# A change to a kernel

A Trainium2 kernel in Tile for eight cores. Each change is traced through the code before it is run; then its result is given, and at the end why.

## The inputs

From the reference program:

~~~python
kernel_name = 'mk_adaln_d2_jaxref_r8_0ebbdf'
~~~

The reference program's inputs, by name, type and shape, before any split over the cores:

~~~text
L0_attn_x: bfloat16 [8, 512, 128]
L0_attn_w_qkv: bfloat16 [384, 128]
L0_attn_w_out: bfloat16 [128, 128]
L0_attn_b_out: bfloat16 [128]
L0_ffn_gate_w: bfloat16 [8, 128]
L0_ffn_w1: bfloat16 [8, 128, 352]
L0_ffn_w2: bfloat16 [8, 352, 128]
L0_ffn_w3: bfloat16 [8, 128, 352]
L0_ffn_sw1: bfloat16 [128, 192]
L0_ffn_sw2: bfloat16 [192, 128]
L0_ffn_sw3: bfloat16 [128, 192]
L0_c: bfloat16 [8, 128]
L0_wmod: bfloat16 [128, 768]
L1_attn_wq_lat: bfloat16 [128, 32]
L1_attn_wk_lat: bfloat16 [128, 32]
L1_attn_wv_lat: bfloat16 [128, 32]
L1_attn_wq_heads: bfloat16 [32, 128]
L1_attn_wk_heads: bfloat16 [32, 128]
L1_attn_wv_heads: bfloat16 [32, 128]
L1_attn_w_proj: bfloat16 [128, 128]
L1_attn_b_proj: bfloat16 [128]
L1_ffn_Wr: bfloat16 [128, 8]
L1_ffn_W1: bfloat16 [8, 128, 128]
L1_ffn_W2: bfloat16 [8, 128, 128]
L1_c: bfloat16 [8, 128]
L1_wmod: bfloat16 [128, 768]
~~~

## The kernel

This version passes the check below. Parts that the changes do not touch are left out, as marked.

~~~python
import concourse.bass as bass
import concourse.tile as tile
from concourse import mybir
BF = mybir.dt.bfloat16
F32 = mybir.dt.float32
FR = mybir.dt.float32r
U32 = mybir.dt.uint32
I32 = mybir.dt.int32
AF = mybir.ActivationFunctionType
ALU = mybir.AluOpType
AX = mybir.AxisListType
ENG = mybir.EngineType
# ... lines 13 to 21 left out
def kernel(tc: tile.TileContext, ins: dict, outs: list) -> None:
    nc = tc.nc
    out = outs[0]
    V, S, P, G = nc.vector, nc.scalar, nc.tensor, nc.gpsimd
    with (
        tc.sbuf_pool(name="w", bufs=1) as wp,
        tc.sbuf_pool(name="a", bufs=2) as ap_,
        tc.psum_pool(name="ps", bufs=2) as pp,
        nc.allow_low_precision("bf16 matmul operands"),
        nc.allow_non_contiguous_dma("small parameter loads"),
    ):
        made = {}
        def W(name, shape, dt=BF):
            if name not in made:
                made[name] = wp.tile(shape, dt, name=name)
            return made[name]
        def T(name, shape, dt=BF, bufs=2):
            return ap_.tile(shape, dt, name=name, tag=name, bufs=bufs)
        def PS(name="m", shape=(128, 512), dt=F32):
            return pp.tile(list(shape), dt, name=name, tag=name, bufs={"m": 2, "s": 3}[name])
        def big():
            return PS("s", (128, 1024))
        x0 = W("x0", [128, 4, 128])
# ... lines 45 to 54 stand in the diff
        nc.sync.dma_start(out=wout[:], in_=ins["L0_attn_w_out"][:, :])
        brow = W("brow", [1, 2, 128])
        nc.sync.dma_start(out=brow[:, 0, :], in_=ins["L0_attn_b_out"].rearrange("(o d) -> o d", o=1))
        nc.sync.dma_start(out=brow[:, 1, :], in_=ins["L1_attn_b_proj"].rearrange("(o d) -> o d", o=1))
        gw = W("gw", [8, 128])
        nc.sync.dma_start(out=gw[:], in_=ins["L0_ffn_gate_w"][:, :])
        sw1 = W("sw1", [128, 256])
        sw3 = W("sw3", [128, 256])
        sw2 = W("sw2", [128, 2, 128])
        w1 = W("w1", [128, 8, 352])
        w3 = W("w3", [128, 8, 352])
        w2a = W("w2a", [128, 16, 128])
        w2b = W("w2b", [96, 8, 128])
        fw1 = W("fw1", [128, 8, 128])
        fw2 = W("fw2", [128, 8, 128])
        w2v = ins["L0_ffn_w2"]
        nc.sync.dma_start(out=sw2[:, 0, :], in_=ins["L0_ffn_sw2"][0:128, :])
        nc.sync.dma_start(out=sw2[0:64, 1, :], in_=ins["L0_ffn_sw2"][128:192, :])
        for c in range(2):
            nc.sync.dma_start(out=w2a[:, c * 8:c * 8 + 8, :],
                              in_=w2v[:, c * 128:c * 128 + 128, :].rearrange("e p d -> p e d"))
        nc.sync.dma_start(out=w2b[:], in_=w2v[:, 256:352, :].rearrange("e p d -> p e d"))
        nc.sync.dma_start(out=sw1[:, 0:192], in_=ins["L0_ffn_sw1"][:, :])
        nc.sync.dma_start(out=sw3[:, 0:192], in_=ins["L0_ffn_sw3"][:, :])
        nc.sync.dma_start(out=w1[:], in_=ins["L0_ffn_w1"].rearrange("e d h -> d e h"))
        nc.sync.dma_start(out=w3[:], in_=ins["L0_ffn_w3"].rearrange("e d h -> d e h"))
# ... lines 81 to 87 left out
        wr = W("wr", [128, 8])
        nc.sync.dma_start(out=wr[:], in_=ins["L1_ffn_Wr"][:, :])
        nc.sync.dma_start(out=fw1[:], in_=ins["L1_ffn_W1"].rearrange("e d f -> d e f"))
        nc.sync.dma_start(out=fw2[:], in_=ins["L1_ffn_W2"].rearrange("e f d -> f e d"))
        ident = W("ident", [128, 128])
# ... lines 93 to 96 left out
        G.affine_select(out=ident[:], in_=onesq[:], pattern=[[1, 128]], base=0,
                        channel_multiplier=-1, compare_op=ALU.is_equal, fill=0.0)
        pid_ = W("pid_", [128, 1], I32)
        G.iota(pid_[:], pattern=[[0, 1]], base=0, channel_multiplier=1)
        epsb = W("epsb", [128, 1], F32)
        V.memset(epsb[:], EPS)
        wpad = [W("wpad0", [128, 2, 16, 32], FR), W("wpad1", [128, 2, 16, 32])]
        wvT = [W("wvT0", [128, 128], FR), W("wvT1", [128, 128])]
        va = [W(f"va{i}", [128, 4, 16, 9]) for i in range(2)]
        V.memset(wpad[0][:].bitcast(F32), 0.0)
        V.tensor_copy(identf[:], ident[:])
        pcl = W("pcl", [128, 1], I32)
        rowq = W("rowq", [128, 1], F32)
        rows = W("rows", [128, 1], F32)
        rown = W("rown", [128, 1], F32)
        V.tensor_scalar(pcl[:], pid_[:], 24, None, op0=ALU.bitwise_and)
        V.tensor_scalar(rowq[:], pcl[:], 0.0, None, op0=ALU.is_equal)
# ... lines 114 to 127 stand in the diff
        G.affine_select(out=cmask[:], in_=onesq[:], pattern=[[1, 128]], base=0,
                        channel_multiplier=-1, compare_op=ALU.is_ge, fill=0.0)
        G.memset(wpad[1][:], 0.0)
        G.memset(va[1][:, :, :, 8:9], 1.0)
        G.memset(sw1[:, 192:256], 0.0)
        G.memset(sw3[:, 192:256], 0.0)
        G.memset(sw2[64:128, 1, :], 0.0)
        sc = W("sc", [128, 2])
        modc = W("modc", [128, 2, 6], F32)
        def modulation(L):
            ng = W("ng", [128, 2], F32)
            V.tensor_scalar(ng[:, L:L + 1], cc[:, L:L + 1], -1.0, 80.0, op0=ALU.mult, op1=ALU.min)
            S.activation(ng[:, L:L + 1], ng[:, L:L + 1], AF.Exp)
            V.tensor_scalar(ng[:, L:L + 1], ng[:, L:L + 1], 1.0, None, op0=ALU.add)
            V.reciprocal(ng[:, L:L + 1], ng[:, L:L + 1])
            V.tensor_tensor(sc[:, L:L + 1], ng[:, L:L + 1], cc[:, L:L + 1], op=ALU.mult)
            mps = PS()
            for i in range(6):
                P.matmul(mps[:, i:i + 1], wmod[L][:, i * 128:(i + 1) * 128], sc[:, L:L + 1], start=True, stop=True)
            V.tensor_copy(modc[:, L, :], mps[:, 0:6])
            for i in (1, 4):
                V.tensor_scalar(modc[:, L, i:i + 1], modc[:, L, i:i + 1], 1.0, None, op0=ALU.add)
        def layer_norm(xt, nt, scale, shift, hT, on_act):
            full = hT.dtype == FR
            dt = F32 if full else BF
            st = T("st", [128, 4, 6], F32)
            mv = T("mv", [128, 4, 2], F32)
            rs = T("rs", [128, 4], F32)
            for t in range(nt):
                V.bn_stats(st[:, t, :], xt[:, t, :])
                V.bn_aggr(mv[:, t, :], st[:, t, :])
            if on_act:
                S.activation(rs[:, 0:nt], mv[:, 0:nt, 1], AF.Ln, bias=epsb[:])
                S.activation(rs[:, 0:nt], rs[:, 0:nt], AF.Exp, scale=-0.5)
            else:
                ve = T("ve", [128, 4], F32)
                G.tensor_scalar(ve[:, 0:nt], mv[:, 0:nt, 1], EPS, None, op0=ALU.add)
                G.tensor_tensor(rs[:, 0:nt], ve[:, 0:nt], mhalf[:, 0:nt], op=ALU.pow)
            xh = T("xhf" if full else "xh", [128, 4 if full else 2, 128], dt, bufs=1 if full else 2)
            tp = PS("m", (128, 512), dt)
            for t in range(nt):
                V.tensor_scalar(xh[:, t, :], xt[:, t, :], mv[:, t, 0:1], rs[:, t:t + 1],
                                op0=ALU.subtract, op1=ALU.mult)
                P.transpose(tp[:, t * 128:(t + 1) * 128], xh[:, t, :], (identf if full else ident)[:])
            V.tensor_scalar(hT, tp[:, 0:nt * 128], scale, shift, op0=ALU.mult, op1=ALU.add)
        def pad(L, s, w):
            w = w.rearrange("p (h d) -> p h d", d=8)
            if s == 0:
                V.tensor_copy(wpad[L][:, 0, :, 0:16].rearrange("p h (c d) -> p h c d", c=2),
# ... lines 177 to 209 stand in the diff
                V.memset(z[:], 0.0)
                nk = 4 if L == 0 else t + 1
                for h in range(16):
                    g, j = divmod(h, 4)
                    r = slice(32 * j, 32 * j + 8)
                    s = PS()
                    P.matmul(s[:, 0:nk * 128], qk[0][r, g, t * 128:t * 128 + 128], qk[1][r, g, 0:nk * 128],
                             start=True, stop=True)
                    if L == 1:
                        V.tensor_tensor(s[:, t * 128:t * 128 + 128], s[:, t * 128:t * 128 + 128], nmaskq[:], op=ALU.add)
                    V.tensor_reduce(z[:, g, 32 * j + 8:32 * j + 9], s[:, 0:nk * 128], axis=AX.X, op=ALU.max)
                zt = PS()
                for g in range(4):
                    P.transpose(zt[:, g * 128:(g + 1) * 128], z[:, g, :], identf[:])
                d = qk[0][:, :, t * 128:t * 128 + 128]
                V.tensor_tensor(d, d, zt[:].rearrange("p (a b) -> p a b", a=4), op=ALU.add)
        def open_o(nt):
            o = PS()[:, 0:144 * nt]
# ... lines 228 to 236 stand in the diff
                        for a in range(2):
                            r = slice(64 * j0 + 32 * a, 64 * j0 + 32 * a + 32)
                            P.matmul(s[:, a * 512 + kk * 256:a * 512 + kk * 256 + 256],
                                     qk[1][r, g, kt * 128:(kt + 1) * 128], qk[0][r, g, q0 * 128:q0 * 128 + 256],
                                     start=True, stop=True)
                    p = T("p", [128, 1024], bufs=4)
                    S.activation(p[:], s[:], AF.Exp, scale=128 ** -0.5)
                    for a in range(2):
                        for t in range(2):
                            for kk in range(2):
                                c0 = a * 512 + kk * 256 + t * 128
                                P.matmul(o[:, t, 2 * pr + a, :], p[:, c0:c0 + 128], va[0][:, 2 * u + kk, 2 * pr + a, :],
                                         start=False, stop=u == 1 and kk == 1, skip_group_check=True)
                    yield
        def attn1(qk, q0, nt, o, safe):
            blocks, c = [], 0
            for kt in range(q0 + nt):
                f = max(kt, q0)
                blocks.append((kt, c, f))
                c += (q0 + nt - f) * 128
            for pr in range(8):
                g, j0 = divmod(pr, 2)
                s = big()
                for kt, c0, f in blocks:
                    w = (q0 + nt - f) * 128
                    for a in range(2):
                        r = slice(64 * j0 + 32 * a, 64 * j0 + 32 * a + 32)
                        P.matmul(s[:, a * 512 + c0:a * 512 + c0 + w], qk[1][r, g, kt * 128:(kt + 1) * 128],
                                 qk[0][r, g, f * 128:f * 128 + w], start=True, stop=True)
                def diag(x):
                    if nt == 2:
                        return x[:].rearrange("p (a b c) -> p a b c", a=2, b=2)[:, :, :, 0:128]
                    return x[:].rearrange("p (a b) -> p a b", a=2)[:, :, c - 128:c].unsqueeze(2)
                mshape = [128, 2, nt, 128]
                if safe:
                    for a in range(2):
                        dv = diag(s)[:, a]
                        V.tensor_tensor(dv, dv, nmask[:].unsqueeze(1).to_broadcast(mshape[:1] + mshape[2:]), op=ALU.add)
                p = T("p", [128, 1024], bufs=4)
                S.activation(p[:].rearrange("p (a b) -> p a b", a=2)[:, :, 0:c],
                             s[:].rearrange("p (a b) -> p a b", a=2)[:, :, 0:c], AF.Exp, scale=8 ** -0.5)
                if not safe:
                    dv = diag(p)
                    V.tensor_tensor(dv, dv, cmask[:].unsqueeze(1).unsqueeze(1).to_broadcast(mshape), op=ALU.mult)
                for a in range(2):
                    for t in range(nt):
                        bl = [b for b in blocks if b[2] <= q0 + t]
                        for i, (kt, c0, f) in enumerate(bl):
                            cc0 = a * 512 + c0 + (q0 + t - f) * 128
                            P.matmul(o[:, t, 2 * pr + a, :], p[:, cc0:cc0 + 128], va[1][:, kt, 2 * pr + a, :],
                                     start=False, stop=i == len(bl) - 1, skip_group_check=True)
                yield
        lst = W("lst", [128, 8, 16], F32)
        def project(L, o, t0, nt, wo, bo, xin, xout):
            n = nt * 128
            ls = lst[:, 4 * L + t0:4 * L + t0 + nt, :]
            V.tensor_scalar(ls, o[:, :, :, 8], 1e-37, None, op0=ALU.max)
            rc = T("rc", [128, 2, 16], F32)
            V.reciprocal(rc[:, 0:nt], ls)
            on = T("on", [128, 2, 128])
            V.tensor_tensor(on[:, 0:nt].rearrange("p t (h d) -> p t h d", d=8), o[:, :, :, 0:8],
                            rc[:, 0:nt].unsqueeze(3).to_broadcast([128, nt, 16, 8]), op=ALU.mult)
            tp = PS("m", (128, 512), BF)
            for t in range(nt):
                P.transpose(tp[:, t * 128:(t + 1) * 128], on[:, t, :], ident[:])
            oT = T("oT", [128, 256])
            V.tensor_copy(oT[:, 0:n], tp[:, 0:n])
            y = PS()
            P.matmul(y[:, 0:n], orow[:], bo[:, 0:n], start=True, stop=False, skip_group_check=True)
            for t in range(nt):
# ... lines 307 to 313 stand in the diff
            ls = T("ls", [128, 2, 8], F32)[:, 0:nt]
            V.tensor_copy(ls, lg[:, 0:nt * 8].rearrange("p (a b) -> p a b", b=8))
            v8 = T("v8", [128, 2, 8], F32)[:, 0:nt]
            ix = T("ix", [128, 2, 8], U32)[:, 0:nt]
            ex = T("ex", [128, 2, 8], F32)[:, 0:nt]
            ss = T("ss", [128, 2], F32)[:, 0:nt]
# ... lines 320 to 352 stand in the diff
                    S.activation(h3[0:rows], s[0:rows, 512:1024], AF.Copy)
                    G.tensor_tensor(gg[0:rows], sl[0:rows], h3[0:rows], op=ALU.mult)
# ... lines 355 to 421 stand in the diff
                    pass
        def weave(main, at):
            for k, _ in enumerate(main):
                for f in at.get(k, ()):
                    f()
        wos = [W(f"wos{i}", [128, 128]) for i in range(2)]
        bos = [W(f"bos{i}", [1, 2, 128]) for i in range(2)]
        gT = W("gT", [128, 8])
        gB = W("gB", [128, 4, 128], F32)
        def prep0():
            tps = PS("m", (128, 512), BF)
            for i in range(3):
                P.transpose(tps[:, i * 128:(i + 1) * 128], wqkv[:, i, :], ident[:])
            pad(0, 0, tps[:, 0:128])
            pad(0, 1, tps[:, 128:256])
            V.tensor_copy(wvT[0][:], tps[:, 256:384])
        def prep_gates():
            gps = PS()
            for L in range(2):
                for i, k in enumerate((2, 5)):
                    P.matmul(gps[:, (2 * L + i) * 128:(2 * L + i + 1) * 128],
                             sc[:, L:L + 1].to_broadcast([128, 128]),
                             wmod[L][:, k * 128:(k + 1) * 128], start=True, stop=True)
            gsg = W("gsg", [128, 512], F32)
            gbf = gB[:].rearrange("p a b -> p (a b)")
            V.tensor_scalar(gsg[:], gps[:], 0.0, -0.5, op0=ALU.is_ge, op1=ALU.add)
# ... lines 448 to 458 left out
            for e in range(0, 8, 4):
                G.tensor_tensor(w2b[:, e:e + 4], w2b[:, e:e + 4], gB[0:96, 1, :].unsqueeze(1).to_broadcast([96, 4, 128]),
                                op=ALU.mult)
            for t in range(2):
                G.tensor_tensor(bos[1][:, t, :], gB[0:1, 2, :], brow[:, 1, :], op=ALU.mult)
            G.tensor_tensor(wos[1][:], gB[:, 2, :], wproj[:], op=ALU.mult)
            G.tensor_tensor(fw2[:], fw2[:], gB[:, 3, :].unsqueeze(1).to_broadcast([128, 8, 128]), op=ALU.mult)
        def prep1():
            tp3 = PS("m", (128, 512), BF)
            P.transpose(tp3[:, 0:8], gw[:], ident[0:8, 0:8])
            P.transpose(tp3[0:96, 128:256], wlat[:].rearrange("p a b -> p (a b)"), ident[:])
            V.tensor_copy(gT[:], tp3[:, 0:8])
            latT = W("latT", [96, 128])
            V.tensor_copy(latT[:], tp3[0:96, 128:256])
            for i in range(3):
                p = PS()
                r = slice(32 * i, 32 * i + 32)
                P.matmul(p[:, 0:128], latT[r, :], whd[r, :], start=True, stop=True)
                if i < 2:
                    pad(1, i, p[:, 0:128])
                else:
                    V.tensor_copy(wvT[1][:], p[:, 0:128])
        xa = W("xa", [128, 4, 128], F32)
        xb = W("xb", [128, 4, 128], F32)
        xc = W("xc", [128, 4, 128], F32)
        yo1 = W("yo1", [128, 384])
        yo2 = W("yo2", [128, 130])
        qk0 = [W(f"qk0{s}", [128, 4, 512], FR) for s in range(2)]
# ... lines 487 to 556 stand in the diff
        def check(sl, col):
            lv, ov = lst[:, sl, :], okt[:].rearrange("p (a b) -> p a b", b=16)[:, sl, :]
            V.tensor_scalar(ov, lv, LMIN, None, op0=ALU.is_gt)
            V.scalar_tensor_tensor(ov, lv, LMAX, ov, op0=ALU.is_lt, op1=ALU.mult)
            V.tensor_reduce(yo2[:, 128 + col:129 + col], okt[:, sl.start * 16:sl.stop * 16], axis=AX.X, op=ALU.add)
        def store(ev, t0, nt):
            if nt == 1:
                nc.sync.dma_start(out=out[:, t0 * 128:(t0 + 1) * 128, :].rearrange("r p d -> p r d"), in_=ev[:, :, 0:128])
            else:
                for t in range(nt):
                    nc.sync.dma_start(out=out[:, (t0 + t) * 128:(t0 + t + 1) * 128, :].rearrange("r p d -> p r d"),
                                      in_=ev[:, :, t * 128:(t + 1) * 128])
        groups = [list(range(8))]
        def gather(ev, yo):
            with tc.collective(replica_groups=groups, shared_outs=[ev[:]], sems=1) as col:
                (recv,) = col.sems
                inc = col.remote_dma_broadcast_einops(ev[:], yo[:], remote_sem=recv, repeat="R p f -> S p R f")
                col.wait_inc(recv, 16, acquire=[ev[:]])
        def early():
            gather(ev1, yo1)
            store(ev1, 0, 3)
            check(slice(0, 7), 0)
        with tc.manual_schedule(engines={ENG.Activation}):
            modulation(0)
# ... lines 581 to 611 left out
~~~

## The check

Each version is built for the chip and then run in the instruction-level simulator with its race detector on. The run must end, and the outputs must be finite and agree with the reference within bounds. A version can fail by a data race, a semaphore race, a deadlock, NaN or inf, wrong values, a read of memory that it has not written, or a refusal by the build. The simulator fills memory that was never written with NaN and refuses most reads of bytes that still belong to an earlier tile. Tile gives a tile its slot at its first write; tiles of one tag take their slots in the order in which the code first writes them, while other ready work may be reordered; a deadlock over slots is found when the kernel is built.

## Change 1, to the kernel above

~~~diff
--- before.py
+++ after.py
@@ -45,10 +45,13 @@
         wqkv = W("wqkv", [128, 3, 128])
         cc = W("cc", [128, 2])
         wmod = [W(f"wmod{i}", [128, 768]) for i in range(2)]
+        xin = ins["L0_attn_x"][0].rearrange("(t p) d -> p t d", p=128)
+        S.preload_act_table_set("natural_log_exp_and_others")
+        nc.sync.dma_start(out=x0[:, 0:2], in_=xin[:, 0:2])
         nc.sync.dma_start(out=cc[:, 0:1], in_=ins["L0_c"].rearrange("o d -> d o"))
-        S.dma_start(out=x0[:], in_=ins["L0_attn_x"][0].rearrange("(t p) d -> p t d", p=128))
+        nc.sync.dma_start(out=wqkv[:], in_=ins["L0_attn_w_qkv"].rearrange("(t p) d -> p t d", p=128))
         nc.sync.dma_start(out=wmod[0][:], in_=ins["L0_wmod"][:, :])
-        S.dma_start(out=wqkv[:], in_=ins["L0_attn_w_qkv"].rearrange("(t p) d -> p t d", p=128))
+        nc.sync.dma_start(out=x0[:, 2:4], in_=xin[:, 2:4])
         nc.sync.dma_start(out=cc[:, 1:2], in_=ins["L1_c"].rearrange("o d -> d o"))
         nc.sync.dma_start(out=wmod[1][:], in_=ins["L1_wmod"][:, :])
         wout = W("wout", [128, 128])
@@ -114,14 +117,14 @@
         V.tensor_scalar(rows[:], pcl[:], 8.0, None, op0=ALU.is_equal)
         V.tensor_scalar(rown[:], rows[:], -1.0, None, op0=ALU.mult)
         orow = W("orow", [1, 128])
-        zrow = W("zrow", [1, 288])
+        zrow = W("zrow", [1, 512])
         V.memset(orow[:], 1.0)
         V.memset(zrow[:], 0.0)
         V.memset(va[0][:, :, :, 8:9], 1.0)
         mhalf = W("mhalf", [128, 8], F32)
         G.memset(mhalf[:], -0.5)
-        ebase = W("ebase", [128, 16], F32)
-        G.memset(ebase[:], 2.718281828459045)
+        half = W("half", [128, 16], F32)
+        G.memset(half[:], 0.5)
         iot = W("iot", [128, 8], F32)
         G.iota(iot[:], pattern=[[1, 8]], base=0, channel_multiplier=0,
                allow_small_or_imprecise_dtypes=True)
@@ -177,33 +180,37 @@
                               w.unsqueeze(2).to_broadcast([128, 16, 2, 8]))
             else:
                 V.tensor_copy(wpad[L][:, 1, :, 0:8], w)
-        def qkv(L, hT, t0, nt, qk, safe, act=()):
+        def values(L, hT, t0, nt):
             n = nt * 128
+            vps = PS()
+            for t in range(nt):
+                P.matmul(vps[:, t * 128:(t + 1) * 128], hT[:, t * 128:(t + 1) * 128], wvT[L][:], start=True, stop=True)
+            V.tensor_copy(va[L][:, t0:t0 + nt, :, 0:8], vps[:, 0:n].rearrange("p (t h d) -> p t h d", t=nt, d=8))
+        def wgrp(L, s, g):
+            return wpad[L][:, s, 4 * g:4 * g + 4, :].rearrange("p a b -> p (a b)")
+        def qk_tokens(L, hT, t0, qk, g0, ng, shift, k_act=False):
             lo = t0 * 128
-            for g in range(4):
-                p = big()
-                for s in (1, 0):
-                    P.matmul(p[:, s * 512:s * 512 + n], wpad[L][:, s, 4 * g:4 * g + 4, :].rearrange("p a b -> p (a b)"),
-                             hT, start=True, stop=True)
-                pq, pk = p[:, 0:n], p[:, 512:512 + n]
-                if g in act:
-                    S.activation(qk[1][:, g, lo:lo + n], pk, AF.Identity, bias=rown[:])
-                else:
-                    V.tensor_scalar(qk[1][:, g, lo:lo + n], pk, rown[:], None, op0=ALU.add)
-                if safe:
-                    V.tensor_scalar(qk[0][:, g, lo:lo + n], pq, rowq[:], None, op0=ALU.mult)
-                else:
-                    f = T("f", [128, 512], F32)
-                    V.tensor_scalar(f[:, 0:n], pq, rows[:], rowq[:], op0=ALU.mult, op1=ALU.add)
-                    V.tensor_tensor(qk[0][:, g, lo:lo + n], f[:, 0:n], pq, op=ALU.mult)
-                if g == 0:
-                    vps = PS()
-                    for t in range(nt):
-                        P.matmul(vps[:, t * 128:(t + 1) * 128], hT[:, t * 128:(t + 1) * 128], wvT[L][:],
-                                 start=True, stop=True)
-                    V.tensor_copy(va[L][:, t0:t0 + nt, :, 0:8],
-                                  vps[:, 0:n].rearrange("p (t h d) -> p t h d", t=nt, d=8))
-                yield
+            p = big()
+            for s in (1, 0):
+                for i in range(ng):
+                    P.matmul(p[:, s * 512 + i * 256:s * 512 + i * 256 + 256], wgrp(L, s, g0 + i), hT, start=True, stop=True)
+            pq, pk = (p[:, s * 512:s * 512 + 256 * ng] for s in range(2))
+            dq, dk = (qk[s][:, g0:g0 + ng, lo:lo + 256] for s in range(2))
+            r = lambda a: a.rearrange("p (a b) -> p a b", a=ng)
+            if shift == "none":
+                (S.copy if k_act else V.tensor_copy)(dk, r(pk))
+                V.tensor_copy(dq, r(pq))
+                return
+            if k_act:
+                S.activation(dk, r(pk), AF.Identity, bias=rown[:])
+            else:
+                V.tensor_scalar(dk, r(pk), rown[:], None, op0=ALU.add)
+            if shift == "max":
+                V.tensor_scalar(dq, r(pq), rowq[:], None, op0=ALU.mult)
+            else:
+                f = T("f", [128, 512], F32)[:, 0:256 * ng]
+                V.tensor_scalar(f, pq, rows[:], rowq[:], op0=ALU.mult, op1=ALU.add)
+                V.tensor_tensor(dq, r(f), r(pq), op=ALU.mult)
         def true_max(L, qk, tiles):
             for t in tiles:
                 z = T("z", [128, 4, 128], F32, bufs=1)
@@ -228,9 +235,9 @@
             P.matmul(o, orow[:], zrow[:, 0:144 * nt], start=True, stop=False, skip_group_check=True)
             return o.rearrange("p (t h d) -> p t h d", t=nt, d=9)
         def attn0(qk, q0, o, safe):
-            for pr in range(8):
-                g, j0 = divmod(pr, 2)
-                for u in range(2):
+            for u in range(2):
+                for pr in range(8):
+                    g, j0 = divmod(pr, 2)
                     s = big()
                     for kk in range(2):
                         kt = 2 * u + kk
@@ -307,7 +314,7 @@
                 P.matmul(y[:, t * 128:(t + 1) * 128], oT[:, t * 128:(t + 1) * 128], wo,
                          start=False, stop=t == nt - 1, skip_group_check=True)
             V.tensor_tensor(xout, y[:, 0:n].rearrange("p (t d) -> p t d", d=128), xin, op=ALU.add)
-        def route(hT, nt, gT, on_act):
+        def route(hT, nt, gT, exp_on):
             lg = PS()
             for t in range(nt):
                 P.matmul(lg[:, t * 8:(t + 1) * 8], hT[:, t * 128:(t + 1) * 128], gT, start=True, stop=True)
@@ -320,33 +327,51 @@
             for t in range(nt):
                 V.max(v8[:, t, :], ls[:, t, :])
             V.tensor_tensor(ex, ls, v8[:, :, 0:1].to_broadcast([128, nt, 8]), op=ALU.subtract)
-            if on_act:
-                S.activation(ex, ex, AF.Exp)
-            else:
-                G.tensor_tensor(ex, ebase[:, 0:nt * 8].rearrange("p (a b) -> p a b", b=8), ex, op=ALU.pow)
             for t in range(nt):
                 V.max_index(ix[:, t, :], v8[:, t, :], ls[:, t, :])
             fx = T("fx", [128, 2, 2], F32)[:, 0:nt]
             V.tensor_copy(fx, ix[:, :, 0:2])
             eq = T("eq", [128, 2, 2, 8], F32)[:, :, 0:nt]
-            for k in range(2):
-                V.tensor_tensor(eq[:, k], iot[:].unsqueeze(1).to_broadcast([128, nt, 8]),
-                                fx[:, :, k:k + 1].to_broadcast([128, nt, 8]), op=ALU.is_equal)
+            V.tensor_tensor(eq, iot[:].unsqueeze(1).unsqueeze(1).to_broadcast([128, 2, nt, 8]),
+                            fx.rearrange("p t k -> p k t").unsqueeze(3).to_broadcast([128, 2, nt, 8]), op=ALU.is_equal)
             V.tensor_tensor(eq[:, 0], eq[:, 0], eq[:, 1], op=ALU.add)
-            V.tensor_reduce(ss, ex, axis=AX.X, op=ALU.add)
-            V.reciprocal(ss, ss)
-            V.tensor_tensor(eq[:, 0], eq[:, 0], ex, op=ALU.mult)
-            cb = T("cb", [128, 2, 8], F32, bufs=3)[:, 0:nt]
-            V.tensor_tensor(cb, eq[:, 0], ss.unsqueeze(2).to_broadcast([128, nt, 8]), op=ALU.mult)
-            return cb
-        def ffn0(hT, cb, xin, xout):
+            def finish(out):
+                if exp_on == "exp":
+                    S.activation(ex, ex, AF.Exp)
+                else:
+                    S.activation(ex, ex, AF.Tanh, scale=0.5)
+                    den = T("den", [128, 2, 8], F32)[:, 0:nt]
+                    V.tensor_scalar(den, ex, -1.0, 1.0, op0=ALU.mult, op1=ALU.add)
+                    V.reciprocal(den, den)
+                    V.scalar_tensor_tensor(ex, ex, 1.0, den, op0=ALU.add, op1=ALU.mult)
+                V.tensor_reduce(ss, ex, axis=AX.X, op=ALU.add)
+                V.tensor_tensor(eq[:, 0], eq[:, 0], ex, op=ALU.mult)
+                V.reciprocal(ss, ss)
+                V.tensor_tensor(out, eq[:, 0], ss.unsqueeze(2).to_broadcast([128, nt, 8]), op=ALU.mult)
+            return finish
+        def scaled(hT, cb, nt, xs):
+            n = nt * 128
+            ne = 512 // n
+            for e in range(0, 8, ne):
+                p = PS()
+                for k in range(ne):
+                    for t in range(nt):
+                        P.matmul(p[:, k * n + t * 128:k * n + t * 128 + 128],
+                                 cb[:, t, e + k:e + k + 1].to_broadcast([128, 128]), ident[:], start=True, stop=True)
+                V.tensor_tensor(xs[:, e:e + ne, :], hT.unsqueeze(1).to_broadcast([128, ne, n]),
+                                p[:].rearrange("p (a b) -> p a b", a=ne), op=ALU.mult)
+        def open_y(n):
+            y = PS()[:, 0:n]
+            P.matmul(y, orow[:], zrow[:, 0:n], start=True, stop=False, skip_group_check=True)
+            return y
+        def ffn0(hT, xs, xin, xout, splits):
             def job(rows, chunks, split):
                 s = big()
-                for i, (a, b) in enumerate(chunks):
+                for i, (a, b, xe) in enumerate(chunks):
                     P.matmul(s[0:rows, i * 256:(i + 1) * 256], a, hT, start=True, stop=True)
-                    P.matmul(s[0:rows, 512 + i * 256:512 + (i + 1) * 256], b, hT, start=True, stop=True)
+                    P.matmul(s[0:rows, 512 + i * 256:512 + (i + 1) * 256], b, xe, start=True, stop=True)
                 sl = T("sl", [128, 512], bufs=3)
-                gg = T("gg", [128, 512], bufs=6)
+                gg = T("gg", [128, 512], bufs=4)
                 S.activation(sl[0:rows], s[0:rows, 0:512], AF.Silu)
                 if split:
                     h3 = T("h3c", [128, 512], bufs=3)
@@ -355,67 +380,65 @@
                 else:
                     V.tensor_tensor(gg[0:rows], sl[0:rows], s[0:rows, 512:1024], op=ALU.mult)
                 return gg
-            y = PS()
-            gg = job(128, [(sw1[:, c * 128:c * 128 + 128], sw3[:, c * 128:c * 128 + 128]) for c in range(2)], False)
-            for t in range(2):
-                for c in range(2):
-                    P.matmul(y[:, t * 128:t * 128 + 128], gg[:, c * 256 + t * 128:c * 256 + t * 128 + 128], sw2[:, c, :],
-                             start=c == 0, stop=c == 1)
-            V.tensor_tensor(xout, y[:, 0:256].rearrange("p (t d) -> p t d", d=128), xin, op=ALU.add)
-            yield
+            y = open_y(256)
+            jobs = [(128, [(sw1[:, c * 128:c * 128 + 128], sw3[:, c * 128:c * 128 + 128], hT, sw2[:, c, :]) for c in range(2)])]
             for e in range(0, 8, 2):
-                g3 = job(96, [(w1[:, e + k, 256:352], w3[:, e + k, 256:352]) for k in range(2)], True)
+                for k in range(2):
+                    jobs.append((128, [(w1[:, e + k, c * 128:(c + 1) * 128], w3[:, e + k, c * 128:(c + 1) * 128],
+                                        xs[:, e + k, :], w2a[:, 8 * c + e + k, :]) for c in range(2)]))
+                jobs.append((96, [(w1[:, e + k, 256:352], w3[:, e + k, 256:352], xs[:, e + k, :], w2b[:, e + k, :])
+                                  for k in range(2)]))
+            for ji, (rows, chunks) in enumerate(jobs):
+                gg = job(rows, [c[:3] for c in chunks], ji in splits)
+                for i, c in enumerate(chunks):
+                    for t in range(2):
+                        P.matmul(y[:, t * 128:t * 128 + 128], gg[0:rows, i * 256 + t * 128:i * 256 + t * 128 + 128], c[3],
+                                 start=False, stop=ji == len(jobs) - 1 and i == 1, skip_group_check=True)
                 yield
-                g12 = []
-                for k in range(2):
-                    g12.append(job(128, [(w1[:, e + k, c * 128:(c + 1) * 128], w3[:, e + k, c * 128:(c + 1) * 128])
-                                         for c in range(2)], False))
-                    yield
-                y = PS()
-                for k in range(2):
-                    for t in range(2):
-                        yy = y[:, (2 * k + t) * 128:(2 * k + t + 1) * 128]
-                        for c in range(2):
-                            P.matmul(yy, g12[k][:, c * 256 + t * 128:c * 256 + t * 128 + 128], w2a[:, 8 * c + e + k, :],
-                                     start=c == 0, stop=False)
-                        P.matmul(yy, g3[0:96, k * 256 + t * 128:k * 256 + t * 128 + 128], w2b[:, e + k, :],
-                                 start=False, stop=True)
-                for k in range(2):
-                    for t in range(2):
-                        V.scalar_tensor_tensor(xout[:, t, :], y[:, (2 * k + t) * 128:(2 * k + t + 1) * 128],
-                                               cb[:, t, e + k:e + k + 1], xout[:, t, :], op0=ALU.mult, op1=ALU.add)
-        def ffn1(hT, cb, nt, xin, xout, fast):
+            V.tensor_tensor(xout, y.rearrange("p (t d) -> p t d", d=128), xin, op=ALU.add)
+        def ffn1(xs, nt, xin, xout):
             n = nt * 128
-            acc = xin
             ne = 1024 // n
+            y = open_y(n)
             for e in range(0, 8, ne):
                 s = big()
                 q = T("q", [128, 1024])
                 r = T("r", [128, 1024])
                 for k in range(ne):
-                    P.matmul(s[:, k * n:(k + 1) * n], fw1[:, e + k, :], hT, start=True, stop=True)
-                for b in range(2):
-                    sl = slice(512 * b, 512 * b + 512)
-                    if fast:
-                        S.activation(r[:, sl], s[:, sl], AF.Relu)
-                        V.tensor_tensor(q[:, sl], r[:, sl], r[:, sl], op=ALU.mult)
-                    else:
-                        V.tensor_scalar(r[:, sl], s[:, sl], 0.0, None, op0=ALU.max)
-                        G.tensor_tensor(q[:, sl], r[:, sl], r[:, sl], op=ALU.mult)
-                    y = PS()
-                    me = ne // 2
-                    for k in range(me):
-                        for t in range(nt):
-                            c0 = k * n + t * 128
-                            P.matmul(y[:, c0:c0 + 128], q[:, 512 * b + c0:512 * b + c0 + 128],
-                                     fw2[:, e + me * b + k, :], start=True, stop=True)
-                    for k in range(me):
-                        ex = e + me * b + k
-                        for t in range(nt):
-                            c0 = k * n + t * 128
-                            V.scalar_tensor_tensor(xout[:, t, :] if ex == 7 else acc[:, t, :], y[:, c0:c0 + 128],
-                                                   cb[:, t, ex:ex + 1], acc[:, t, :], op0=ALU.mult, op1=ALU.add)
-                    yield
+                    P.matmul(s[:, k * n:(k + 1) * n], fw1[:, e + k, :], xs[:, e + k, :], start=True, stop=True)
+                S.activation(r[:], s[:], AF.Relu)
+                G.tensor_tensor(q[:], r[:], r[:], op=ALU.mult)
+                for k in range(ne):
+                    for t in range(nt):
+                        P.matmul(y[:, t * 128:t * 128 + 128], q[:, k * n + t * 128:k * n + t * 128 + 128],
+                                 fw2[:, e + k, :], start=False, stop=e + k == 7, skip_group_check=True)
+                yield
+            V.tensor_tensor(xout, y.rearrange("p (t d) -> p t d", d=128), xin, op=ALU.add)
+        def ffn1_last(hT, xin, xout):
+            s = big()
+            q = T("q", [128, 1024])
+            r = T("r", [128, 1024])
+            for k in range(8):
+                P.matmul(s[:, k * 128:(k + 1) * 128], fw1[:, k, :], hT, start=True, stop=True)
+            for b in range(2):
+                sl = slice(512 * b, 512 * b + 512)
+                S.activation(r[:, sl], s[:, sl], AF.Relu)
+                G.tensor_tensor(q[:, sl], r[:, sl], r[:, sl], op=ALU.mult) if b == 0 else \
+                    S.activation(q[:, sl], r[:, sl], AF.Square)
+            y = big()
+            for k in range(8):
+                P.matmul(y[:, k * 128:(k + 1) * 128], q[:, k * 128:(k + 1) * 128], fw2[:, k, :], start=True, stop=True)
+            cb = yield
+            ac = T("ac", [128, 2, 128], F32)
+            for k in range(8):
+                a = ac[:, k % 2, :]
+                if k == 1:
+                    V.tensor_scalar(a, y[:, k * 128:(k + 1) * 128], cb[:, 0, k:k + 1], None, op0=ALU.mult)
+                else:
+                    V.scalar_tensor_tensor(a, y[:, k * 128:(k + 1) * 128], cb[:, 0, k:k + 1], xin if k == 0 else a,
+                                           op0=ALU.mult, op1=ALU.add)
+            V.tensor_tensor(xout, ac[:, 0, :], ac[:, 1, :], op=ALU.add)
+            yield
         def drain(*gens):
             for g in gens:
                 for _ in g:
@@ -487,70 +510,93 @@
         qk1 = [W(f"qk1{s}", [128, 4, 512]) for s in range(2)]
         nmask = W("nmask", [128, 128])
         nmaskq = W("nmaskq", [128, 128])
+        xs0 = [W(f"xs0{i}", [128, 8, 256]) for i in range(2)]
+        xs1 = [W("xs10", [128, 8, 256]), W("xs11", [128, 8, 128])]
         def layers(safe, early_send=None):
-            hT = W("hTa", [128, 512], FR)
-            layer_norm(x0, 4, modc[:, 0, 1:2], modc[:, 0, 0:1], hT[:], True)
-            gq = qkv(0, hT[:], 0, 4, qk0, safe, () if safe else (0,))
-            hs, cbs = {}, {}
+            sh = "max" if safe else "self"
+            hT = [W(f"hTa{i}", [128, 256], FR) for i in range(2)]
+            def norm0(hf):
+                layer_norm(x0[:, 2 * hf:2 * hf + 2], 2, modc[:, 0, 1:2], modc[:, 0, 0:1], hT[hf][:], True)
+            def qk0g(hf, g, n):
+                return lambda: qk_tokens(0, hT[hf][:], 2 * hf, qk0, g, n, sh, k_act=hf == 0 and g == 0)
+            def v0(hf):
+                return lambda: values(0, hT[hf][:], 2 * hf, 2)
+            norm0(0)
+            qk0g(0, 0, 1)()
+            oA = open_o(2)
             if safe:
-                drain(gq)
+                norm0(1)
+                for f in (v0(0), v0(1), qk0g(0, 1, 1), qk0g(0, 2, 2), qk0g(1, 0, 2), qk0g(1, 2, 2)):
+                    f()
                 true_max(0, qk0, range(4))
+                at = {}
             else:
-                next(gq)
-            oA = open_o(2)
-            at = {} if safe else {0: [lambda: next(gq)], 2: [lambda: next(gq)],
-                                  3: [lambda: drain(gq)], 4: [lambda: modulation(1)], 6: [prep_gates], 9: [prep1]}
+                v0(0)()
+                at = {0: [qk0g(0, 1, 1)], 1: [lambda: norm0(1), qk0g(0, 2, 2)], 4: [qk0g(1, 0, 2), v0(1)], 5: [qk0g(1, 2, 2)],
+                      8: [lambda: modulation(1)], 9: [prep_gates]}
             weave(attn0(qk0, 0, oA, safe), at)
-            def projA():
-                project(0, oA, 0, 2, wos[0][:], bos[0][:].rearrange("p a b -> p (a b)"), x0[:, 0:2, :], xa[:, 0:2, :])
-            def normA():
-                hs[0] = W("h20", [128, 256])
-                layer_norm(xa[:, 0:2, :], 2, modc[:, 0, 4:5], modc[:, 0, 3:4], hs[0][:], False)
-            def routeA():
-                cbs[0] = route(hs[0][:], 2, gT[:], True)
+            h1, rt = {}, {}
+            def proj0(hf, o):
+                project(0, o, 2 * hf, 2, wos[0][:], bos[0][:].rearrange("p a b -> p (a b)"),
+                        x0[:, 2 * hf:2 * hf + 2, :], xa[:, 2 * hf:2 * hf + 2, :])
+            def norm1(hf):
+                h1[hf] = W(f"h2{hf}", [128, 256])
+                layer_norm(xa[:, 2 * hf:2 * hf + 2, :], 2, modc[:, 0, 4:5], modc[:, 0, 3:4], h1[hf][:], False)
+                rt[hf] = route(h1[hf][:], 2, gT[:], "tanh" if hf else "exp")
+            def mix0(hf):
+                cb = T("cb", [128, 2, 8])
+                rt[hf](cb[:])
+                scaled(h1[hf][:], cb, 2, xs0[hf][:])
             oB = open_o(2)
-            weave(attn0(qk0, 2, oB, safe), {1: [projA], 4: [normA], 8: [routeA]})
-            def projB():
-                project(0, oB, 2, 2, wos[0][:], bos[0][:].rearrange("p a b -> p (a b)"), x0[:, 2:4, :], xa[:, 2:4, :])
-                hs[1] = W("h21", [128, 256])
-                layer_norm(xa[:, 2:4, :], 2, modc[:, 0, 4:5], modc[:, 0, 3:4], hs[1][:], False)
-            def routeB():
-                cbs[1] = route(hs[1][:], 2, gT[:], False)
-            projB()
-            weave(ffn0(hs[0][:], cbs[0], xa[:, 0:2, :], xb[:, 0:2, :]), {4: [routeB]})
+            weave(attn0(qk0, 2, oB, safe), {0: [] if safe else [prep1], 1: [lambda: proj0(0, oA)], 4: [lambda: norm1(0)],
+                                            9: [lambda: mix0(0)]})
+            proj0(1, oB)
+            norm1(1)
+            weave(ffn0(h1[0][:], xs0[0], xa[:, 0:2, :], xb[:, 0:2, :], (3, 6, 9, 12)), {6: [lambda: mix0(1)]})
             def ln1(hf):
                 h = T("h3", [128, 256])
                 layer_norm(xb[:, 2 * hf:2 * hf + 2, :], 2, modc[:, 1, 1:2], modc[:, 1, 0:1], h[:], False)
-                drain(qkv(1, h[:], 2 * hf, 2, qk1, safe))
-            weave(ffn0(hs[1][:], cbs[1], xa[:, 2:4, :], xb[:, 2:4, :]), {1: [lambda: ln1(0)]})
+                for g in (0, 2):
+                    qk_tokens(1, h[:], 2 * hf, qk1, g, 2, "max" if safe else "none")
+                values(1, h[:], 2 * hf, 2)
+            weave(ffn0(h1[1][:], xs0[1], xa[:, 2:4, :], xb[:, 2:4, :], (3, 6, 9, 12)), {1: [lambda: ln1(0)]})
+            S.preload_act_table_set("natural_log_exp_and_others")
             bo1 = bos[1][:].rearrange("p a b -> p (a b)")
-            def post(o, t0, nt):
+            h4 = {}
+            def post(o, t0, nt, on_act):
                 project(1, o, t0, nt, wos[1][:], bo1, xb[:, t0:t0 + nt, :], xc[:, t0:t0 + nt, :])
-                h = T("h4", [128, 256])
-                layer_norm(xc[:, t0:t0 + nt, :], nt, modc[:, 1, 4:5], modc[:, 1, 3:4], h[:, 0:nt * 128], True)
-                return h, route(h[:, 0:nt * 128], nt, wr[:], True)
+                h4[t0] = T("h4", [128, 256])
+                layer_norm(xc[:, t0:t0 + nt, :], nt, modc[:, 1, 4:5], modc[:, 1, 3:4], h4[t0][:, 0:nt * 128], on_act)
+                rt[t0] = route(h4[t0][:, 0:nt * 128], nt, wr[:], "exp")
+            def mix1(t0, nt, xs):
+                cf = T("cf", [128, 2, 8], F32)[:, 0:nt]
+                rt[t0](cf)
+                cb = T("cb", [128, 2, 8])[:, 0:nt]
+                G.tensor_tensor(cb, cf, half[:, 0:nt * 8].rearrange("p (a b) -> p a b", b=8), op=ALU.pow)
+                scaled(h4[t0][:, 0:nt * 128], cb, nt, xs)
+            def y1(t0, nt):
+                return yo1[:, t0 * 128:(t0 + nt) * 128].rearrange("p (t d) -> p t d", d=128)
             if safe:
                 true_max(1, qk1, (0, 1))
             o1 = open_o(2)
-            weave(attn1(qk1, 0, 2, o1, safe), {})
-            ln1(1)
+            weave(attn1(qk1, 0, 2, o1, safe), {3: [lambda: ln1(1)]})
             if safe:
                 true_max(1, qk1, (2, 3))
             o2 = open_o(1)
-            r1 = []
-            weave(attn1(qk1, 2, 1, o2, safe), {2: [lambda: r1.append(post(o1, 0, 2))]})
+            weave(attn1(qk1, 2, 1, o2, safe), {1: [lambda: post(o1, 0, 2, False)], 6: [lambda: mix1(0, 2, xs1[0][:])]})
             o3 = open_o(1)
-            f1 = ffn1(r1[0][0][:], r1[0][1], 2, xc[:, 0:2, :], yo1[:, 0:256].rearrange("p (t d) -> p t d", d=128), False)
-            r2 = []
-            def f2():
-                h, cb = r2[0]
-                drain(ffn1(h[:, 0:128], cb, 1, xc[:, 2:3, :], yo1[:, 256:384].rearrange("p (t d) -> p t d", d=128), False))
-            weave(attn1(qk1, 3, 1, o3, safe), {0: [lambda: next(f1)], 1: [lambda: next(f1)], 2: [lambda: r2.append(post(o2, 2, 1)), lambda: next(f1)],
-                                               3: [lambda: drain(f1)], 5: [f2]})
+            weave(attn1(qk1, 3, 1, o3, safe), {0: [lambda: post(o2, 2, 1, False)],
+                                               2: [lambda: drain(ffn1(xs1[0], 2, xc[:, 0:2, :], y1(0, 2)))],
+                                               4: [lambda: mix1(2, 1, xs1[1][:])],
+                                               6: [lambda: drain(ffn1(xs1[1], 1, xc[:, 2:3, :], y1(2, 1)))]})
             if early_send:
                 early_send()
-            h, cb = post(o3, 3, 1)
-            drain(ffn1(h[:, 0:128], cb, 1, xc[:, 3:4, :], yo2[:, 0:128].rearrange("p (t d) -> p t d", d=128), True))
+            post(o3, 3, 1, True)
+            f = ffn1_last(h4[3][:, 0:128], xc[:, 3, :], yo2[:, 0:128])
+            next(f)
+            cf = T("cf", [128, 2, 8], F32)[:, 0:1]
+            rt[3](cf)
+            f.send(cf)
         ev1 = W("ev1", [128, 8, 384])
         ev2 = W("ev2", [128, 8, 130])
         okt = W("okt", [128, 128], F32)
~~~

### Trace

1. The hunks, in order.
 - Loads: `x0` comes in two halves, all on sync; an activation table preload is added.
 - Constants: `zrow` becomes [1,512]; `ebase` becomes `half` (0.5).
 - `qkv` becomes `values` and `qk_tokens`, over 256 tokens and up to two groups in one `big()`.
 - `attn0`: `u` becomes the outer loop.
 - `route` returns a closure `finish`; `scaled` and `open_y` are new; both FFNs accumulate all experts into one PSUM `y`; `ffn1_last` is new.
 - `layers`: a new weave schedule, with `prep1` moved into the second attention; buffers `xs0*` and `xs1*`.

2. Loads. `x0[:, 0:2]` and `x0[:, 2:4]` together cover all four token tiles. `norm0(0)` reads the first half and `norm0(1)` the second. The table name `natural_log_exp_and_others` exists according to the Trainium skill's ScalarE page. The preload method's internals are not printed.

3. `qk_tokens`. With ng=2, columns are s*512 + i*256, so q fills bank 0 of the pair and k bank 1, and each matmul is 256 wide. With ng=1 only columns 0:256 and 512:768 are written, and `pq`, `pk` read exactly 256 each. Destination `qk[s][:, g0:g0+ng, lo:lo+256]` matches the [128, ng, 256] view. Each V instruction takes one PSUM input; `tensor_tensor(dq, r(f), r(pq))` has `f` in SBUF.

4. Does `shift == "none"` still compute attention? `wpad[1]` is zeroed by `G.memset`, q is stored twice at d 0:16 and k only at 0:8. The k rows 8:16 are therefore zero, the second q copy contributes nothing, and the raw score remains. Softmax does not change under a missing shift; the printed `check` on `lst` watches the sums. Magnitudes cannot be bounded from the printed lines.

5. Does `attn0` read tokens before they exist? On the fast path `qk0g(0,0,1)` and `v0(0)` run first. Trip 0 (u=0, pr=0) and trip 1 read g=0. After yield 0 g=1 is written, for trips 2 and 3. After yield 1 `norm0(1)` runs and g=2,3 are written, for trips 4 to 7. After yields 4 and 5 tokens 256:512 of all four groups and `va[0][:, 2:4]` are written. Trip 8 (u=1) is the first to read kt=2,3. Trip 15 ends with stop at kk=1. In the safe branch everything is written before `true_max`.

6. Accumulation in `o`: one `start=True` matmul over all 288 columns sets the bits and writes zeros; later ones use `start=False`, so reordering `u` keeps the sum. The same applies to `open_y`: n is 256 or 128, within the 512 of `zrow`. No other tile shares that bank while `y` lives.

7. PSUM total: "m" 2 x 1 bank, "s" 3 x 2 banks, 8 banks. Can the "m" slots deadlock? At `oB = open_o(2)`, `oA` is still unread, so both slots are taken. After yield 0 `prep1` asks for `tp3`, while the reads of `oA` come in `proj0(0, oA)` after yield 1. The first write of `tp3` must wait for `oA`'s release.

8. What must run for that release: `V.tensor_scalar(ls, o[:, :, :, 8], ...)`, the reciprocal, and `V.tensor_tensor(on...)`. They need finished `oA` matmuls and fresh "rc" and "on" tiles, nothing from `prep1`. Only Activation is in manual order (`manual_schedule(engines={ENG.Activation})`), and none of these is on it. Vector work that is ready may pass `prep1`'s blocked copies, so the slot is freed and `tp3` gets it. The project's own `tp` is first written after `prep1`'s `p` tiles, which cycle through that one slot with V copies as readers. No cycle closes.

9. Other "m" moments. First `ffn0`: `y` plus `scaled`'s p at yield 6. Second: `y` plus `ln1`'s tp and vps. `o1` plus `ln1(1)`. `o2` opened with `o1` held: the next request is `post(o1)`'s `tp`, after the reads of `o1`. `o3` with `o2`: `post(o2)` is at yield 0 and reads first. Then `o3` plus `y`, and after its release `o3` plus `scaled`'s p. Two at most.

10. Activation's fixed order: does any ACT instruction wait for a later one? `mix0(0)`'s Exp at yield 9 needs `norm1(0)`, whose layer norm uses GpSimd pow. The Tanh in `mix0(1)` needs `route` from before the first `ffn0`. All point backward.

11. `route`. `eq` is [128,2,nt,8]; `iot` is broadcast over two dims and `fx` permuted to k,t; shapes agree. Tanh form: (1+tanh(x/2))/(1-tanh(x/2)) = exp(x), with x ≤ 0 and the denominator from 1 to 2, so no division by zero. `ex`, `eq`, `ss` have two slots; at most routes 0 and 1 overlap, since `mix0(0)` ends before `norm1(1)`. `rt[0]` is rewritten in layer 1 after its use.

12. `scaled`. lhsT is cb broadcast to 128 columns, so the product with `ident` is cb[token] on every partition. nt=2: n=256, ne=2; nt=1: n=128, ne=4; both fill 512 columns. Sum at e=0, k=0: columns 0:256. At the last pass e=6, k=1: 256:512. One PSUM operand, bf16 output to SBUF. `cb` is bf16, as `ident` is.

13. `ffn0` mathematics: scaling the input of w3 per token scales the gated product linearly, so the weighted sum is right; the shared job uses unscaled `hT`. 13 jobs: 0 shared, splits 3, 6, 9, 12 are the 96-row ones. On those, all reads use `0:rows` and `w2b` has 96 partitions. `xs0[1]` is written at yield 6 of the first call, before the second. The split product on GpSimd reads SBUF `sl` and `h3`.

14. `ffn1`: relu(√c·h)² = c·relu(h)². `half` covers 16 columns; `cf` is nonnegative. `xs1[0]` is written at yield 6 of the `o2` weave and read at yield 2 of the next; `xs1[1]` is written at 4 and read at 6. nt=1 gives ne=8, one pass, stop at 7.

15. `ffn1_last`: `next(f)` runs to `cb = yield`, `send(cf)` to the final yield, so no StopIteration. k=0 starts `ac[:,0]` from `xin`, k=1 starts `ac[:,1]`, the rest add. Two PSUM banks of `y`, each slice inside one bank.

16. Names: `prep1` fills `gT` before `norm1(0)` at yield 4, and `wpad[1]`, `wvT[1]` before `ln1`. `modulation(1)` (8) precedes `prep_gates` (9), which precedes `proj0`. Growth of `xs*` is 14 KiB per partition; the printed tiles stay well short of the limit.

17. Weighing: no fault found. The riskiest access is `tp3` in step 7, closed by the independent V reads in `project`; after it come bf16 rounding of the combine weights and the unshifted layer 1 scores. The forecast is a pass.

Verdict before the run: it passes the check (chance of passing: 77 in 100).

### Result

The version passed the check.

## Why change 1 passed

A near version read memory that it had not written, or went out of bounds:

~~~text
concourse.bass_interp.WorkerFailure: Worker process crashed during simulation: 1 (exit code 1), 2 (exit code 1), 4 (exit code 1), 5 (exit code 1), 6 (exit code 1), 7 (exit code 1), 8 (exit code 1)
Worker 1 raised RuntimeError: Attempt to read data for sbuf tensor va0_169 (id: 37) accessed memory that's partially uninitialized
(The other workers' errors are in this exception's `raised`, and on stderr.)
~~~

From that version to this one:

~~~diff
--- before.py
+++ after.py
@@ -532,5 +532,6 @@
                 at = {}
             else:
-                at = {0: [v0(0), qk0g(0, 1, 1)], 1: [lambda: norm0(1), qk0g(0, 2, 2)], 4: [qk0g(1, 0, 2), v0(1)], 5: [qk0g(1, 2, 2)],
+                v0(0)()
+                at = {0: [qk0g(0, 1, 1)], 1: [lambda: norm0(1), qk0g(0, 2, 2)], 4: [qk0g(1, 0, 2), v0(1)], 5: [qk0g(1, 2, 2)],
                       8: [lambda: modulation(1)], 9: [prep_gates]}
             weave(attn0(qk0, 0, oA, safe), at)
~~~

The most fragile point is the first trip of `attn0` on the fast path. `weave` runs the callbacks under key 0 only after the generator's first `yield`. By then trip 0 (u=0, pr=0) has issued its score matmuls and also the product with `va[0][:, 2 * u + kk, 2 * pr + a, :]`, which reads token tiles 0 and 1.

Those tiles are filled by `values`, through `V.tensor_copy(va[L][:, t0:t0 + nt, :, 0:8], ...)`. The line `v0(0)()`, called before the weave, does this in time. Tiles 2 and 3 are written by `v0(1)` after yield 4, and first read at trip 8.

The near version listed `v0(0)` under key 0, so the values came one trip late. Only `V.memset(va[0][:, :, :, 8:9], 1.0)` preceded the read, and eight of every nine columns had never been written. That fits the message, which names `va0_169` and "partially uninitialized". It names no instruction; the pair is likely a trip 0 value matmul and the missing copy.

The deciding rule is the simulator's refusal of unwritten bytes, shown by the message. The late order itself follows from the code: a dependency can only be tracked to a write that the code has already issued.

On a chip. No chip run of this version is shown, and a pass in the simulator leaves that open.

The trace in hindsight. The forecast was right. Step 5 decided it: "`qk0g(0,0,1)` and `v0(0)` run first", although the weighing named `tp3` the riskiest access. Step 11's bound "at most routes 0 and 1 overlap" holds but is loose: `mix0(0)` finishes route 0 at yield 9 of the second attention, and `norm1(1)` starts route 1 only after that weave, so in code order none overlap; the two slots suffice anyway. The result settles the doubts about the `tp3` slot (steps 7 to 9) and, for the check's inputs, the unshifted scores of step 4. Steps 2 and 8 lean on unprinted parts, the preload's internals and the rest of the manual schedule; step 16's space claim has no sum.

To carry over. When producers are woven into a generator's trips, check that every part of a buffer read before the first `yield`, values as well as queries and keys, is written before the weave begins, because a callback under key 0 comes after trip 0.
